# A change to a kernel

A Trainium2 kernel in raw Bass. Each change is traced through the code before it is run; then its result is given, and at the end why.

## The inputs

From the reference program:

~~~python
kernel_name = 'mk_sandwich_d2_jaxref_r8_8ca83f'
~~~

The reference program's inputs, by name, type and shape:

~~~text
L0_attn_hidden_states: float32 [16, 512, 128]
L0_attn_Wq: float32 [128, 128]
L0_attn_Wk: float32 [128, 128]
L0_attn_Wv: float32 [128, 128]
L0_attn_Wb: float32 [4, 128]
L0_attn_conv_q: float32 [128, 4]
L0_attn_conv_k: float32 [128, 4]
L0_attn_conv_v: float32 [128, 4]
L0_attn_fir_s: float32 [4, 32, 3]
L0_attn_fir_m: float32 [4, 32, 15]
L0_attn_fir_l: float32 [4, 32, 63]
L0_attn_gate_w: float32 [4, 5, 128]
L0_attn_gate_b: float32 [4, 5]
L0_attn_log_temp: float32 [4, 1]
L0_attn_eps_param: float32 [4, 1]
L0_attn_norm_w: float32 [32]
L0_attn_Wo: float32 [128, 128]
L0_ffn_g1: float32 [128]
L0_ffn_be1: float32 [128]
L0_ffn_mix_w: float32 [128, 128]
L0_ffn_mix_b: float32 [128]
L0_ffn_g2: float32 [128]
L0_ffn_be2: float32 [128]
L0_ffn_router_w: float32 [128, 8]
L0_ffn_w1: float32 [8, 128, 512]
L0_ffn_b1: float32 [8, 512]
L0_ffn_w2: float32 [8, 512, 128]
L0_ffn_b2: float32 [8, 128]
L1_attn_gamma: float32 [128]
L1_attn_wq: float32 [128, 128]
L1_attn_wk: float32 [128, 128]
L1_attn_wv: float32 [128, 128]
L1_attn_wa: float32 [128, 128]
L1_attn_wg: float32 [128, 128]
L1_attn_wo: float32 [128, 128]
L1_ffn_W1: float32 [128, 512]
L1_ffn_b1: float32 [512]
L1_ffn_quantum_phases: float32 [512]
L1_ffn_quantum_weights_real: float32 [512]
L1_ffn_quantum_weights_imag: float32 [512]
L1_ffn_W2: float32 [512, 128]
L1_ffn_b2: float32 [128]
~~~

## The kernel

This version passes the check below. Parts that the changes do not touch are left out, as marked.

~~~python
import concourse.bass as bass
from concourse import mybir
from contextlib import ExitStack
FP32 = mybir.dt.float32
ALU = mybir.AluOpType
ACT = mybir.ActivationFunctionType
AX = mybir.AxisListType
BATCH, SEQ, D = 16, 512, 128
P = 128
TPS = SEQ // P
NT = BATCH * TPS
H, DH = 4, 32
# ... lines 13 to 15 left out
TAPS = 4
# ... lines 17 to 19 left out
NGATE = 5
NE, FF = 8, 512
FC = FF // P
PADW = 2 * WIN + WIN - 1
class Chain:
    def __init__(self, eng, sem, turn=0, per_turn=0, start=0, waits=None):
        self.sem_of_waits = waits
        self.eng, self.sem, self.base, self.per_turn, self.n = eng, sem, turn * per_turn, per_turn, start
    def __call__(self, ins):
        self.n += 1
        ins.then_inc(self.sem, 1)
        self.eng.wait_ge(self.sem, self.base + self.n)
    def apart(self, ins):
        self(ins)
        self.eng.sem_inc(self.sem_of_waits, 1)
    def end(self):
        assert self.n == self.per_turn, (self.n, self.per_turn)
def wait_apart(eng, sem, value, waits):
    eng.wait_ge(sem, value)
    eng.sem_inc(waits, 1)
def tensors(nc, ctx, tag):
    ctx.callback(nc.all_engine_barrier)
    def sb(name, shape, dt=FP32):
        return ctx.enter_context(nc.sbuf_tensor(f"{tag}_{name}", shape, dt))
    def pb(name, shape, dt=FP32):
        return ctx.enter_context(nc.psum_tensor(f"{tag}_{name}", shape, dt))
    def sem(name):
        held = ctx.enter_context(nc.semaphore(f"{tag}_{name}"))
        ctx.callback(nc.gpsimd.sem_clear, held)
        return held
    return sb, pb, sem
def heads(ap):
    return ap.rearrange("p t (h d) -> p (t h) d", h=H)
def flat(ap):
    return ap.rearrange("p t d -> p (t d)")
def nth(i, u, n, of, side=2):
    return i * (side * of) + (side * n + u + 1)
def one(ap):
    return ap.rearrange("p a n -> p (a n)")
def over(ap, n):
    return ap.unsqueeze(2).to_broadcast([ap.shape[0], ap.shape[1], n])
def row_norm(dve, src, dst, mv, rstd):
    for t in range(TPS):
        ins = dve.tensor_scalar(dst[t], src[t], mv[:, t, 0:1], rstd[:, t:t + 1], ALU.subtract, ALU.mult)
    return ins
def tiles_of(ap):
    return [ap[:, t, :] for t in range(TPS)]
def pair_stats(dve, link, srcs, st, mv, ready):
    for u in range(len(srcs)):
        for t, x in enumerate(srcs[u]()):
            ins = dve.bn_stats(st[u][:, t, :], x)
        link.apart(ins)
        for t in range(TPS):
            ins = dve.bn_aggr(mv[u][:, t, :], st[u][:, t, :])
        ins.then_inc(ready, 1)
def row_stats(dve, link, x, st, mv):
    for t in range(TPS):
        ins = dve.bn_stats(st[:, t, :], x[:, t, :])
        if t == TPS - 1:
            link.apart(ins)
    for t in range(TPS):
        last = dve.bn_aggr(mv[:, t, :], st[:, t, :])
    return last
def delta_inputs(nc, x, w, scr, res):
    with ExitStack() as ctx:
        sb, pb, sem = tensors(nc, ctx, "di")
        two = lambda name, shape: [sb(f"{name}{u}", shape) for u in range(2)]
        wq, wk, wv = (sb(n, [D, D]) for n in ("wq", "wk", "wv"))
        wg = sb("wg", [D, H * NGATE + H])
        taps = sb("taps", [D, 3, TAPS])
        gate_b = sb("gate_b", [P, H * NGATE])
        log_temp = sb("log_temp", [P, H])
        mhalf = sb("mhalf", [P, H * TPS])
        lower = sb("lower", [P, CH])
        upper = sb("upper", [P, CH])
        zrow = sb("zrow", [P, D])
        st, mv, rstd = two("st", [P, TPS, 6]), two("mv", [P, TPS, 2]), two("rstd", [P, TPS])
        xn, xnT = two("xn", [P, TPS, D]), two("xnT", [D, SEQ])
        conv = [two(f"conv{n}", [D, SEQ]) for n in range(3)]
        kact, vact = two("kact", [D, SEQ]), two("vact", [D, SEQ])
# ... lines 100 to 106 stand in the diff
        am, at = two("am", [P, H, TPS, CH]), two("at", [P, H, TPS, CH])
        TAP = (1, 0, 2)
        A = [pb(f"A{u}", [P, 4, 512]) for u in range(2)]
        loaded, consts, x_first, x_rest, x_in, stored, zst, lt, own = (
            sem(n) for n in ("loaded", "consts", "x_first", "x_rest", "x_in", "stored", "zst", "lt", "own"))
# ... lines 112 to 121 stand in the diff
        PAIRS = BATCH // 2
        STORES = 7 * 2
        CONSTS = 6 + 2 * CPT + 1 + H
        SS = 128
        per_head = lambda ap: ap.rearrange("p (g d) -> p g d", d=DH)
        @block.sync
        def _(sp):
            sp.dma_start(X[:, 0:2 * TPS, :], x[0:2, :, :].rearrange("b (t p) d -> p (b t) d", p=P)).then_inc(x_first, 16)
            sp.dma_start(X[:, 2 * TPS:, :], x[2:, :, :].rearrange("b (t p) d -> p (b t) d", p=P)).then_inc(x_rest, 16)
            sp.wait_ge(consts, 1)
            sp.dma_start(scr["xs"].rearrange("(p a) d -> p a d", p=P), zrow[:, :].unsqueeze(1).to_broadcast([P, NTL + DEEP, D])).then_inc(zst, 16)
            for b in range(BATCH):
                sp.dma_start(scr["v"][b, 0:WIN, :], zrow[0:WIN, :]).then_inc(zst, 16)
            sp.wait_ge(x_first, 16)
            sp.sem_inc(x_in, 1)
            sp.wait_ge(x_rest, 16)
            sp.sem_inc(x_in, PAIRS - 1)
            with sp.Fori(0, PAIRS) as i:
                rows = lambda name, u: scr[name][bass.ds(2 * i + u, 1), :, :].rearrange("a p n -> (a p) n")
                for u in range(2):
                    sp.wait_ge(v_ready, nth(i, u, 0, 1))
                    sp.dma_start(scr["v"][bass.ds(2 * i + u, 1), WIN:WIN + SEQ, :].rearrange("a (t p) d -> p (a t) d", p=P), vt[u][:, :, :]).then_inc(stored, 16)
                for name, src, ready, n, of in (("vb", vb, vb_ready, 0, 1), ("k", kt, tok_ready, 0, 1), ("kb", kb, kb_ready, 0, 1)):
                    for u in range(2):
                        sp.wait_ge(ready, nth(i, u, n, of))
                        sp.dma_start(rows(name, u), flat(src[u][:, :, :])).then_inc(stored, 16)
                for u in range(2):
                    sp.wait_ge(act_ready, nth(i, u, 1, 3))
                    sp.dma_start(rows("qT", u), kq[u][:, 1, :]).then_inc(stored, 16)
                for u in range(2):
                    for name, src, ready in (("attnT", at, at_ready), ("A", am, am_ready)):
                        sp.wait_ge(ready, nth(i, u, 0, 1) + (2 if ready is at_ready else 0))
                        sp.dma_start(rows(name, u), src[u][:, :, :, :].rearrange("p h t c -> p (h t c)")).then_inc(stored, 16)
            sp.wait_ge(stored, 16 * STORES * (PAIRS + 1))
            sp.wait_ge(zst, 16 * (BATCH + 1))
        @block.gpsimd
        def _(pool):
            const = Chain(pool, consts)
            for dst, value in ((zrow, 0.0), (ident, 0.0), (lower, -1.0), (upper, 1.0), (mhalf, -0.5)):
                const(pool.memset(dst[:, :], value))
            const(pool.affine_select(out=ident[:, :], in_=ident[:, :], compare_op=ALU.not_equal, fill=1.0,
                                     base=0, pattern=[[-1, P]], channel_multiplier=1))
            for c in range(CPT):
                rows = slice(CH * c, CH * c + CH)
                const(pool.affine_select(out=lower[rows, :], in_=lower[rows, :], compare_op=ALU.is_gt, fill=0.0,
                                         base=0, pattern=[[-1, CH]], channel_multiplier=1))
                const(pool.affine_select(out=upper[rows, :], in_=upper[rows, :], compare_op=ALU.is_ge, fill=0.0,
                                         base=0, pattern=[[1, CH]], channel_multiplier=-1))
            const(pool.memset(head_of[:, :], 0.0))
            for h in range(H):
                const(pool.memset(head_of[h * DH:(h + 1) * DH, h:h + 1], 1.0))
            def norm_powers(i):
                for u in range(2):
                    wait_apart(pool, sums_ready, nth(i, u, 0, 1), pool_waits)
                    pool.tensor_scalar(rstd[u][:, :], mv[u][:, :, 1], 1e-5, None, ALU.add).then_inc(eps_added, 1)
# ... lines 177 to 185 stand in the diff
                for u in range(2):
                    pool.wait_ge(v_ready, nth(i, u, 0, 1))
                    pool.tensor_tensor(heads(vb[u][:, :, :]), heads(vt[u][:, :, :]), over(beta[u][:, :], DH), ALU.mult).then_inc(vb_ready, 1)
                for u in range(2):
                    pool.wait_ge(tok_ready, nth(i, u, 0, 1))
                    pool.tensor_tensor(heads(kb[u][:, :, :]), heads(kt[u][:, :, :]), over(beta[u][:, :], DH), ALU.mult).then_inc(kb_ready, 1)
                for u in range(2):
                    pool.wait_ge(ss_ready, nth(i, u, 1, 2))
                    pool.tensor_tensor(res["rq"][:, bass.ds((2 * i + u) * TPS, TPS), :], ss[u][:, 1, :].rearrange("p (t h) -> p t h", h=H),
                                       mhalf[:, :].rearrange("p (t h) -> p t h", h=H), ALU.pow).then_inc(rq_ready, 1)
                for u in range(2):
                    pool.wait_ge(masked, nth(i, u, 0, 1))
                    bt = beta[u][:, :].rearrange("p (t h) -> p h t", t=TPS).unsqueeze(3).to_broadcast([P, H, TPS, CH])
                    pool.tensor_tensor(am[u][:, :, :, :], am[u][:, :, :, :], bt, ALU.mult).then_inc(am_ready, 1)
            norm_powers(0)
            with pool.Fori(0, PAIRS - 1) as i:
                pair(i, True)
# ... lines 203 to 209 stand in the diff
                pair_stats(dve, link, [lambda: rows(i, 0), lambda: rows(i, 1)], st, mv, sums_ready)
                link.end()
            def norm(i):
                for u in range(2):
                    dve.wait_ge(rstd_ready, nth(i, u, 0, 1))
                    row_norm(dve, rows(i, u), tiles_of(xn[u]), mv[u], rstd[u]).then_inc(xn_ready, 1)
            def pair(i, more):
                link = Chain(dve, own, i, K, waits=dve_waits)
                for n in range(3):
                    for j in range(TAPS - 1):
                        s = TAPS - 1 - j
                        for u in range(2):
                            if j == 0:
                                dve.wait_ge(tap_done, nth(i, u, n, 3))
                            ins = dve.scalar_tensor_tensor(conv[n][u][:, s:], A[u][:, 1 + n, 0:SEQ - s], taps[:, TAP[n], j:j + 1],
                                                           conv[n][u][:, s:], ALU.mult, ALU.add)
                            if j == TAPS - 2:
# ... lines 227 to 232 stand in the diff
                            dve.tensor_tensor(res["logits"][:, bass.ds((2 * i + u) * TPS, TPS), :],
                                              A[u][:, 0, 0:96].rearrange("p (t g) -> p t g", t=TPS)[:, :, 0:20],
                                              gate_b[:, :].unsqueeze(1).to_broadcast([P, TPS, 20]), ALU.add).then_inc(logits_ready, 1)
# ... lines 236 to 248 stand in the diff
                    dve.wait_ge(gram_done, nth(i, u, 0, 1))
                    for dst, n, mask, ready in ((am, 0, lower, masked), (at, 1, upper, at_ready)):
                        m = mask[:, :].unsqueeze(1).unsqueeze(1).to_broadcast([P, H, TPS, CH])
                        src = A[u][:, :, 0:2 * TPS * CH].rearrange("p h (t n c) -> p h t n c", t=TPS, n=2)[:, :, :, n, :]
                        dve.tensor_tensor(dst[u][:, :, :, :], src, m, ALU.mult).then_inc(ready, 1)
                link.end()
            dve.wait_ge(loaded, 16 * 8)
            dve.wait_ge(consts, CONSTS)
            dve.wait_ge(x_in, 1)
            dve.sem_inc(at_ready, 2)
            sums(0)
            norm(0)
            with dve.Fori(0, PAIRS - 1) as i:
                pair(i, True)
            pair(PAIRS - 1, False)
        @block.scalar
        def _(act_e):
            for dst, src in ((wq, "wqT"), (wk, "wkT"), (wv, "wvT"), (wg, "gatesT")):
                act_e.dma_start(dst[:, :], w[src]).then_inc(loaded, 16)
            act_e.dma_start(taps[:, :, :], w["taps"]).then_inc(loaded, 16)
            act_e.dma_start(gate_b[:, :], w["gate_b"].partition_broadcast(P)).then_inc(loaded, 16)
            act_e.dma_start(log_temp[:, :], w["log_temp"].partition_broadcast(P)).then_inc(loaded, 16)
            act_e.dma_start(res["eps"][:, :], w["eps"].partition_broadcast(P)).then_inc(loaded, 16)
            act_e.sem_inc(stored, 16 * STORES)
            act_e.wait_ge(loaded, 16 * 8)
            act_e.activation(res["inv_temp"][:, :], log_temp[:, :], ACT.Exp, scale=-1.0).then_inc(lt, 1)
            def rows_by_channel(i):
                for u in range(2):
                    act_e.wait_ge(xT_done, nth(i, u, 0, 1))
                    act_e.activation(xnT[u][:, :], A[u][:, 0, :], ACT.Copy).then_inc(xnT_ready, 1)
            def pair(i, more):
                def started(n):
                    for u in range(2):
                        act_e.wait_ge(proj_done, nth(i, u, n, 3))
                        act_e.activation(conv[n][u][:, :], A[u][:, 1 + n, :], ACT.Copy, scale=taps[:, TAP[n], TAPS - 1:TAPS]).then_inc(tap_done, 1)
                def activated(n, dst):
                    for u in range(2):
                        act_e.wait_ge(conv_ready, nth(i, u, n, 3))
                        act_e.activation(dst[u], conv[n][u][:, :], ACT.Silu).then_inc(act_ready, 1)
                    if n < 2:
                        for u in range(2):
                            act_e.wait_ge(act_ready, nth(i, u, n, 3))
                            act_e.activation(sq[n][u][:, :], dst[u], ACT.Square).then_inc(sq_ready, 1)
                started(0)
                act_e.wait_ge(stored, (i + 1) * (16 * STORES))
                for u in range(2):
                    act_e.wait_ge(gates_done, nth(i, u, 0, 1))
                    act_e.activation(beta[u][:, :].rearrange("p (t h) -> p t h", t=TPS), A[u][:, 0, 0:96].rearrange("p (t g) -> p t g", t=TPS)[:, :, 20:24],
                                     ACT.Sigmoid).then_inc(beta_ready, 1)
                started(1)
# ... lines 299 to 304 stand in the diff
                    act_e.activation(flat(vt[u][:, :, :]), A[u][:, 3, :], ACT.Copy).then_inc(v_ready, 1)
                for u in range(2):
                    act_e.wait_ge(back_done, nth(i, u, 0, 1))
                    act_e.activation(kq[u][:, 0, :], A[u][:, 1, :], ACT.Copy).then_inc(back_ready, 1)
                if more:
                    rows_by_channel(i + 1)
            rows_by_channel(0)
            with act_e.Fori(0, PAIRS - 1) as i:
                pair(i, True)
            pair(PAIRS - 1, False)
        @block.tensor
        def _(pe):
            pe.wait_ge(loaded, 16 * 8)
            pe.wait_ge(consts, CONSTS)
            def rows_by_channel(i):
                for u in range(2):
                    pe.wait_ge(xn_ready, nth(i, u, 0, 1))
                    for t in range(TPS):
                        ins = pe.transpose(A[u][:, 0, t * P:(t + 1) * P], xn[u][:, t, :], ident[:, :])
                    ins.then_inc(xT_done, 1)
            def pair(i, more):
                for n, wt in enumerate((wk, wq, wv)):
                    for u in range(2):
                        if n == 0:
                            pe.wait_ge(xnT_ready, nth(i, u, 0, 1))
                            pe.wait_ge(at_ready, nth(i, u, 0, 1))
                        pe.matmul(A[u][:, 1 + n, :], wt[:, :], xnT[u][:, :], start=True, stop=True).then_inc(proj_done, 1)
                    if n == 0:
                        for u in range(2):
                            for t in range(TPS):
                                ins = pe.matmul(A[u][:, 0, t * 24:(t + 1) * 24], xnT[u][:, t * P:(t + 1) * P], wg[:, :], start=True, stop=True)
                            ins.then_inc(gates_done, 1)
                def rows_of(n, bank, src):
                    for u in range(2):
                        pe.wait_ge(act_ready, nth(i, u, n, 3))
                        for t in range(TPS):
                            ins = pe.transpose(A[u][:, bank, t * P:(t + 1) * P], src[u][:, t * P:(t + 1) * P], ident[:, :])
                        ins.then_inc(tok_done, 1)
                def squares_of(n):
                    for u in range(2):
                        pe.wait_ge(sq_ready, nth(i, u, n, 2))
                        if n == 0:
                            pe.wait_ge(logits_ready, nth(i, u, 0, 1))
                        else:
                            pe.wait_ge(ss_ready, nth(i, u, 0, 2))
                        for t in range(TPS):
                            at_ = SS + (n * TPS + t) * H
                            ins = pe.matmul(A[u][:, 0, at_:at_ + H], sq[n][u][:, t * P:(t + 1) * P], head_of[:, :], start=True, stop=True)
                        ins.then_inc(sums_done, 1)
                rows_of(0, 1, kact)
                squares_of(0)
                squares_of(1)
                rows_of(2, 3, vact)
                for u in range(2):
                    pe.wait_ge(tok_ready, nth(i, u, 0, 1))
                    for t in range(TPS):
                        ins = pe.transpose(A[u][:, 1, t * P:(t + 1) * P], kt[u][:, t, :], ident[:, :])
                    ins.then_inc(back_done, 1)
                if more:
# ... lines 364 to 369 stand in the diff
                    for t in range(TPS):
                        for c in range(CPT):
                            cols = slice(t * P + c * CH, t * P + (c + 1) * CH)
                            for h in range(H):
                                rows = slice(DH * h, DH * h + DH)
                                ins = pe.matmul(A[u][CH * c:CH * c + CH, h, t * 2 * CH:(t + 1) * 2 * CH],
                                                kq[u][rows, 0, cols], kq[u][rows, :, cols], start=True, stop=True)
                    ins.then_inc(gram_done, 1)
            rows_by_channel(0)
            with pe.Fori(0, PAIRS - 1) as i:
                pair(i, True)
            pair(PAIRS - 1, False)
def fir_and_inverses(nc, w, scr, res):
    with ExitStack() as ctx:
        sb, pb, sem = tensors(nc, ctx, "fi")
        NG = H * NGATE
        GC = 4
        F3 = len(FIRS)
        vwin = sb("vwin", [P, BATCH, NWIN, D])
        vst = [sb(f"vst{n}", [P, GC, P]) for n in range(2)]
        TB = 4
        toep = [sb(f"toep{n}", [P, GC * F3, WIN]) for n in range(TB)]
        tmp = [sb(f"tmp{n}", [P, 2, F3, WIN]) for n in range(2)]
        pw = sb("pw", [P, WIN, NG])
        pf = sb("pf", [P, H, F3, WIN])
        oc = sb("oc", [P, WIN, D])
        mx, sm = sb("mx", [P, NT * H]), sb("sm", [P, NT * H])
        gain = sb("gain", [P, H])
        GP = 2
        SHARE = BATCH // GP // 2
        first = {"pool": 0, "dve": SHARE}
        am = {e: [sb(f"am_{e}{m}", [P, CH, CH]) for m in range(2)] for e in ("pool", "dve")}
        um = {e: [sb(f"um_{e}{m}", [P, CH, CH]) for m in range(2)] for e in ("pool", "dve")}
        pr = {e: sb(f"pr_{e}", [P, CH * CH // 4 + CH]) for e in ("pool", "dve")}
        F = [pb(f"F{n}", [P, 2, 512]) for n in range(2)]
        win_in, own, pown, toep_in = sem("win_in"), sem("own"), sem("pown"), [sem(f"toep_in{n}") for n in range(TB)]
        down, fir_summed = sem("down"), sem("fir_summed")
        vst_ready, fir_done, fir_read, exps, prb, pw_out, pw_in, oc_out = (
            sem(n) for n in ("vst_ready", "fir_done", "fir_read", "exps", "prb", "pw_out", "pw_in", "oc_out"))
        mats_in = {e: [sem(f"mats_in_{e}{m}") for m in range(2)] for e in ("pool", "dve")}
        mats_out = {e: [sem(f"mats_out_{e}{m}") for m in range(2)] for e in ("pool", "dve")}
        solved = {e: sem(f"solved_{e}") for e in ("pool", "dve")}
        sub, pf_ready = sem("sub"), sem("pf_ready")
        pool_waits, dve_waits, pe_waits = sem("pool_waits"), sem("dve_waits"), sem("pe_waits")
        block = ctx.enter_context(nc.Block())
        L, PR, eps = res["logits"], res["probs"], res["eps"]
        L4 = L[:, :, :].rearrange("p t (h g) -> p (t h) g", h=H)
        P4 = PR[:, :, :].rearrange("p t (h g) -> p (t h) g", h=H)
        def matrices(eng, e, k):
            g = first[e] + k
            if k >= 2:
                eng.wait_ge(solved[e], k - 1)
            for b in range(GP):
                for c in range(CPT):
                    src = scr["A"][g * GP + b, c * CH:(c + 1) * CH, :].rearrange("i (x j) -> x i j", j=CH)
                    p0 = b * 64 + c * 16
                    eng.dma_start(am[e][k % 2][p0:p0 + 16, :, :], src).then_inc(mats_in[e][k % 2], 16)
        @block.sync
        def _(sp):
            matrices(sp, "dve", 0)
            for b in range(BATCH):
                sp.dma_start(vwin[:, b, :, :], bass.AP(tensor=scr["v"].tensor, offset=b * (SEQ + WIN) * D,
                                                       ap=[[D, P], [WIN * D, NWIN], [1, D]])).then_inc(win_in, 16)
            matrices(sp, "dve", 1)
            with sp.Fori(0, D // GC // TB) as i:
                for u in range(TB):
                    sp.wait_ge(fir_done, TB * i + u + 1)
                    rows = w["fir_pad"][bass.ds((TB * i + u) * (GC * F3), GC * F3), :]
                    src = bass.AP(tensor=rows.tensor, offset=rows.offset, ap=[[1, P], [PADW, GC * F3], [1, WIN]])
                    sp.dma_start(toep[u][:, :, :], src).then_inc(toep_in[u], 16)
            matrices(sp, "pool", 2)
            matrices(sp, "dve", 2)
            sp.wait_ge(fir_summed, D // GC)
            sp.dma_start(scr["ofir"].rearrange("b (j t) d -> (b j) t d", t=WIN), oc[:, :, :]).then_inc(oc_out, 16)
            matrices(sp, "pool", 3)
            matrices(sp, "dve", 3)
            sp.wait_ge(oc_out, 16)
        def solve(eng, e, chain, m, turn):
            A_, U, R = am[e][m], um[e][m], pr[e]
            wait_apart(eng, mats_out[e][m], 16 * (turn + 1), pool_waits if e == "pool" else dve_waits)
# ... lines 450 to 471 left out
        def _(dve):
# ... lines 473 to 480 left out
            dve.tensor_tensor(L4, L4, over(mx[:, :], NGATE), ALU.subtract).then_inc(sub, 1)
# ... lines 482 to 485 left out
            link(dve.reciprocal(sm[:, :], sm[:, :]))
            smh = sm[:, :].rearrange("p (t h) -> p t h", h=H)
            link(dve.tensor_tensor(smh, smh, gain[:, :].unsqueeze(1).to_broadcast([P, NT, H]), ALU.mult))
            link(dve.tensor_tensor(P4, P4, over(sm[:, :], NGATE), ALU.mult))
# ... lines 490 to 496 left out
            def solve_group(k):
                chain = Chain(dve, down, k, SOLVE, waits=dve_waits)
# ... lines 499 to 510 left out
            with dve.Fori(0, H) as h:
                with dve.Fori(0, DH // GC // 2) as k:
                    for u in range(2):
                        grp = h * (DH // GC) + k * 2 + u
# ... lines 515 to 565 left out
def delta_rule(nc, scr, res):
    with ExitStack() as ctx:
        sb, pb, sem = tensors(nc, ctx, "dr")
# ... lines 569 to 577 left out
        S = sb("S", [D, GB, D])
        diag = sb("diag", [D, D])
        PAIRS, PB = 2, GB // 2
# ... lines 581 to 583 left out
        consts, w_done, w_ready, state_zero, pe_waits = (sem(n) for n in ("consts", "w_done", "w_ready", "state_zero", "pe_waits"))
# ... lines 585 to 587 left out
        stored = [sem("stored0"), sem("stored1")]
# ... lines 589 to 607 left out
        def _(pool):
            const = Chain(pool, consts)
            const(pool.memset(diag[:, :], 0.0))
            for h in range(H):
                r = slice(h * DH, (h + 1) * DH)
                const(pool.memset(diag[r, r], 1.0))
        @block.tensor
        def _(pe):
            pe.sem_inc(o_done, TPS + 1)
            pe.sem_inc(w_done, 1)
            def w_part(g, m, b, c):
                if c == 0:
                    wait_apart(pe, w_ready, GB * g + b + 1, pe_waits)
                wait_apart(pe, w_done, CPT * (GB * g + b) + c + 1, pe_waits)
                r = slice(c * CH, (c + 1) * CH)
                for t in range(TPS):
                    for h in range(H):
                        hd = slice(h * DH, (h + 1) * DH)
                        ins = pe.matmul(UW[b % 2][hd, t, r], kb[m][b][r, t, hd], tT[m][b][r, h * TPS + t, :], start=True, stop=True)
                ins.then_inc(w_done, 1)
            def u_chunk(m, n):
                t, c = n // CPT, n % CPT
                r = slice(c * CH, (c + 1) * CH)
                for b in range(GB):
                    for h in range(H):
                        at_ = (b % PB) * D + h * DH
                        pe.matmul(W[b // PB][r, at_:at_ + DH], tT[m][b][r, h * TPS + t, :], vb[m][b][r, t, h * DH:(h + 1) * DH],
                                  start=(b % PB == 0 and h == 0), stop=False, skip_group_check=True)
            def chunk(g, m, n):
# ... lines 637 to 650 left out
                for k in range(PAIRS):
                    wait_apart(pe, ua_ready, g * NS + n * PAIRS + k + 1, pe_waits)
                    for b in range(PB * k, PB * (k + 1)):
                        for h in range(H):
                            hd = slice(h * DH, (h + 1) * DH)
                            ins = pe.matmul(SP_[k][hd, (b % PB) * DH:(b % PB + 1) * DH], kk[m][b][r, t, hd], us[r, b, t, hd],
                                            start=(n == 0 and b % PB == 0), stop=False, skip_group_check=True)
                    ins.then_inc(s_done, 1)
                for b in range(GB):
                    for h in range(H):
                        hd = slice(h * DH, (h + 1) * DH)
# ... lines 662 to 666 left out
            with pe.Fori(0, TURNS // 2) as j:
                for b in range(GB):
                    for c in range(CPT):
                        if b == c == 0:
                            wait_apart(pe, loads[0], LOADS * (j + 1), pe_waits)
                        w_part(2 * j, 0, b, c)
                for m in range(2):
# ... lines 674 to 677 left out
                    for n in range(CPS):
                        chunk(g, m, n)
                        if m == 0:
                            if n == 0:
                                wait_apart(pe, loads[1], LOADS * (j + 1), pe_waits)
                            w_part(g + 1, 1, n // CPT, n % CPT)
        @block.vector
        def _(dve):
            dve.wait_ge(consts, 1 + H)
            with dve.Fori(0, TURNS // 2) as j:
                for m in range(2):
                    g = 2 * j + m
                    dve.memset(S[:, :, :], 0.0).then_inc(state_zero, 1)
                    for n in range(CPS):
                        t, c = n // CPT, n % CPT
                        r = slice(c * CH, (c + 1) * CH)
                        two = lambda ap: ap.rearrange("p (b d) -> p b d", b=PB)
                        for k in range(PAIRS):
                            dve.wait_ge(ws_done, g * NS + n * PAIRS + k + 1)
                            dve.tensor_copy(us[r, PB * k:PB * (k + 1), t, :], two(W[k][r, 0:PB * D])).then_inc(ua_ready, 1)
                        for k in range(PAIRS):
                            dve.wait_ge(s_done, g * NS + n * PAIRS + k + 1)
                            state = SP_[k][:, 0:PB * DH].rearrange("p (b d) -> p b d", b=PB).unsqueeze(2).to_broadcast([D, PB, H, DH])
                            mask = diag[:, :].rearrange("p (h d) -> p h d", h=H).unsqueeze(1).to_broadcast([D, PB, H, DH])
# ... lines 702 to 704 left out
        def _(act_e):
            act_e.sem_inc(w_ready, 2)
            act_e.sem_inc(o_ready, 2)
            for m in range(2):
                act_e.sem_inc(stored[m], 16 * GB)
# ... lines 710 to 712 left out
            with act_e.Fori(0, TURNS // 2) as j:
                for b in range(GB):
                    w_out(2 * j, 0, b)
                for m in range(2):
                    g = 2 * j + m
                    for t in range(TPS):
                        act_e.wait_ge(stored[t % 2], (TPS // 2 * g + t // 2 + 1) * (16 * GB))
# ... lines 720 to 722 left out
                        for b in range(GB):
                            act_e.dma_start(scr["o"][bass.ds(g * GB + b, 1), :, t * D:(t + 1) * D].rearrange("a p n -> (a p) n"), oo[t % 2][:, b, :]).then_inc(stored[t % 2], 16)
                        if m == 0:
                            w_out(g + 1, 1, t)
            for m in range(2):
                act_e.wait_ge(stored[m], 16 * GB * (TPS // 2 * TURNS + 1))
def attention_output(nc, w, scr, res):
    U = 4
    with ExitStack() as ctx:
        sb, pb, sem = tensors(nc, ctx, "ao")
# ... lines 733 to 736 left out
        mhalf = sb("mhalf", [P, TPS * H])
        of, dl, vt = ([each(f"{n}{m}", [P, TPS, D]) for m in range(2)] for n in ("of", "dl", "vt"))
        o, t1, sq, h0, h1, c1 = (each(n, [P, TPS, D]) for n in ("o", "t1", "sq", "h0", "h1", "c1"))
        ss, rs = each("ss", [P, TPS * H]), each("rs", [P, TPS * H])
# ... lines 741 to 744 left out
        consts, loaded, wo_ready, mix_ready, stored, own, pown = (sem(n) for n in ("consts", "loaded", "wo_ready", "mix_ready", "stored", "own", "pown"))
        paths_in = [sem("paths_in0"), sem("paths_in1")]
        paths_used, gated, sum_ready, sq_ready, sums_ready, eps_added, r_ready, rows_ready, tp_done, xT_ready, pr_done, rp_done, x2_ready, x_added, bias_added = (
            sem(n) for n in ("paths_used", "gated", "sum_ready", "sq_ready", "sums_ready", "eps_added", "r_ready", "rows_ready", "tp_done", "xT_ready",
                             "pr_done", "rp_done", "x2_ready", "x_added", "bias_added"))
        pool_waits, dve_waits = sem("pool_waits"), sem("dve_waits")
# ... lines 751 to 756 left out
        def gate(b, k):
            g = PR[:, bass.ds(b * TPS, TPS), :].rearrange("p t (h g) -> p (t h) g", h=H)[:, :, k:k + 1]
            return g.to_broadcast([P, TPS * H, DH])
# ... lines 760 to 773 left out
        def _(pool):
            pool.memset(mhalf[:, :], -0.5).then_inc(consts, 1)
            pool.wait_ge(consts, 1)
            with pool.Fori(0, GROUPS // 2) as j:
                for m in range(2):
                    i = 2 * j + m
                    pool.wait_ge(paths_in[m], PATHS * (j + 1))
                    for u in range(U):
                        pool.wait_ge(sum_ready, nth(i, u, 0, 1, U))
                        pool.tensor_tensor(heads(t1[u][:, :, :]), heads(dl[m][u][:, :, :]), gate(U * i + u, 3), ALU.mult).then_inc(pown, 1)
                        pool.wait_ge(pown, nth(i, u, 0, 1, U))
                        pool.tensor_tensor(t1[u][:, :, :], t1[u][:, :, :], of[m][u][:, :, :], ALU.add).then_inc(gated, 1)
                    for n in range(NORMS):
                        for u in range(U):
                            src, dst, k, scale, eps = (ss[u][:, :], rs[u][:, :], TPS * H, 1.0 / DH, 1e-5) if n == 0 else (mv[u][:, :, 1], rstd[u][:, :], TPS, 1.0, 1e-5)
# ... lines 789 to 794 left out
                            pool.tensor_tensor(dst, dst, mhalf[:, 0:k], ALU.pow).then_inc(r_ready, 1)
        @block.vector
        def _(dve):
# ... lines 798 to 802 left out
            dve.sem_inc(stored, 16 * U)
            K = 5 + 3 * U + 2
            with dve.Fori(0, GROUPS // 2) as j:
                for m in range(2):
                    i = 2 * j + m
                    link = Chain(dve, own, i, K, waits=dve_waits)
# ... lines 809 to 816 left out
                    for u in range(U):
                        ins = dve.tensor_tensor(heads(o[u][:, :, :]), heads(vt[m][u][:, :, :]), gate(U * i + u, 4), ALU.mult)
# ... lines 819 to 822 left out
                    for u in range(U):
                        dve.wait_ge(sq_ready, nth(i, u, 0, 1, U))
                        dve.reduce_sum(ss[u][:, :], heads(sq[u][:, :, :]), axis=AX.X).then_inc(sums_ready, 1)
                    for u in range(U):
                        dve.wait_ge(r_ready, nth(i, u, 0, NORMS, U))
                        dve.tensor_tensor(heads(o[u][:, :, :]), heads(o[u][:, :, :]), over(rs[u][:, :], DH), ALU.mult).then_inc(rows_ready, 1)
# ... lines 829 to 839 left out
                    dve.wait_ge(stored, 16 * U * (i + 1))
# ... lines 841 to 866 left out
        def _(act_e):
            act_e.wait_ge(loaded, CONST)
            with act_e.Fori(0, GROUPS) as i:
                for u in range(U):
                    act_e.wait_ge(sum_ready, nth(i, u, 0, 1, U) + U)
                    act_e.activation(flat(sq[u][:, :, :]), flat(o[u][:, :, :]), ACT.Square).then_inc(sq_ready, 1)
# ... lines 873 to 880 left out
                for u in range(U):
                    act_e.dma_start(scr["c1"][bass.ds(U * i + u, 1), :, :].rearrange("a p n -> (a p) n"), flat(c1[u][:, :, :])).then_inc(stored, 16)
            act_e.wait_ge(stored, 16 * U * (GROUPS + 1))
# ... lines 884 to 908 left out
def route(nc, w, scr, res):
    with ExitStack() as ctx:
        sb, pb, sem = tensors(nc, ctx, "rt")
# ... lines 912 to 917 left out
        ones, before = sb("ones", [P, P]), sb("before", [P, P])
# ... lines 919 to 962 left out
        def _(dve):
            dve.wait_ge(consts, 4)
            link = Chain(dve, own)
            ov = lambda a: over(a[:, :], NE)
# ... lines 967 to 972 left out
            link(dve.reciprocal(sm[:, :], sm[:, :]))
            link(dve.tensor_tensor(E[:, :, :], E[:, :, :], ov(sm), ALU.mult))
            def first_of(vals, best, mask):
                link(dve.reduce_max(best, vals[:, :, :], axis=AX.X))
                link(dve.tensor_tensor(mask[:, :, :], vals[:, :, :], over(best, NE), ALU.is_lt))
# ... lines 978 to 1017 left out
        sb, pb, sem = tensors(nc, ctx, "ex")
# ... lines 1019 to 1141 left out
def gate_loop(nc, w, scr, res):
    with ExitStack() as ctx:
        sb, pb, sem = tensors(nc, ctx, "gl")
        two = lambda name, shape, dt=FP32: [sb(f"{name}{u}", shape, dt) for u in range(2)]
# ... lines 1146 to 1148 left out
        mhalf = sb("mhalf", [P, TPS])
        st, mv, rstd = two("st", [P, TPS, 6]), two("mv", [P, TPS, 2]), two("rstd", [P, TPS])
        f, h, o = (two(n, [P, TPS, D]) for n in ("f", "h", "o"))
        xT, k, a, sg, y = (two(n, [D, SEQ]) for n in ("xT", "k", "a", "sg", "y"))
        yk = [two(f"yk{m}", [P, TOPK, TPS, D]) for m in range(2)]
        sl = [two(f"sl{m}", [P, TOPK, TPS], I32) for m in range(2)]
# ... lines 1155 to 1158 left out
        pool_waits, dve_waits = sem("pool_waits"), sem("dve_waits")
# ... lines 1160 to 1172 left out
        def _(pool):
            pool.memset(mhalf[:, :], -0.5).then_inc(consts, 1)
# ... lines 1175 to 1185 left out
            def powers(i, n):
                for u in range(2):
# ... lines 1188 to 1190 left out
                    pool.tensor_tensor(rstd[u][:, :], rstd[u][:, :], mhalf[:, :], ALU.pow).then_inc(r_ready, 1)
            def pair(i, m, more):
                powers(i, 0)
                if more:
# ... lines 1195 to 1197 left out
                if more:
# ... lines 1199 to 1209 left out
        def _(dve):
# ... lines 1211 to 1213 left out
            K = 15
            with dve.Fori(0, PAIRS // 2) as j:
                for m in range(2):
                    i = 2 * j + m
                    link = Chain(dve, own, i, K, waits=dve_waits)
# ... lines 1219 to 1274 left out
            dve.wait_ge(own, K * PAIRS)
# ... lines 1276 to 1307 left out
def phase_ffn(nc, w, res, out):
# ... lines 1309 to 1314 left out
    with ExitStack() as ctx:
        sb, pb, sem = tensors(nc, ctx, "pf")
# ... lines 1317 to 1320 left out
        mhalf = sb("mhalf", [P, TPS])
# ... lines 1322 to 1326 left out
        bank = [[pb(f"bank{m}{u}", [P, SEQ]) for u in range(U)] for m in range(2)]
# ... lines 1328 to 1332 left out
        pool_waits, dve_waits = sem("pool_waits"), sem("dve_waits")
# ... lines 1334 to 1347 left out
        def _(pool):
            pool.memset(mhalf[:, :], -0.5).then_inc(consts, 1)
            pool.wait_ge(consts, 1)
            pool.sem_inc(x_ready, U)
            def powers(i, n):
                for u in range(U):
# ... lines 1354 to 1356 left out
                    pool.tensor_tensor(rstd[u][:, :], rstd[u][:, :], mhalf[:, :], ALU.pow).then_inc(r_ready, 1)
# ... lines 1358 to 1369 left out
        def _(dve):
# ... lines 1371 to 1392 left out
            K = 3 * U + FC
            with dve.Fori(0, GROUPS) as i:
                link = Chain(dve, own, i, K, waits=dve_waits)
# ... lines 1396 to 1466 left out
def build(nc, w, out):
    scr = {name: nc.dram_tensor(f"scratch_{name}", shape, FP32, kind="Internal").ap() for name, shape in (
        ("v", (BATCH, WIN + SEQ, D)), ("k", (BATCH, P, SEQ)), ("kb", (BATCH, P, SEQ)), ("vb", (BATCH, P, SEQ)), ("qT", (BATCH, D, SEQ)),
        ("A", (BATCH, P, SEQ)), ("attnT", (BATCH, P, SEQ)), ("T", (BATCH // 2, P, CH * CH)), ("probs", (BATCH * SEQ, H * NGATE)),
# ... lines 1471 to 1520 left out
~~~

## The check

Each version is built for the chip and then run in the instruction-level simulator with its race detector on. The run must end, and the outputs must be finite and agree with the reference within bounds. A version can fail by a data race, a semaphore race, a deadlock, NaN or inf, wrong values, a read of memory that it has not written, or a refusal by the build. The simulator fills memory that was never written with NaN and refuses most reads of bytes that still belong to an earlier tile.

## Change 1, to the kernel above

~~~diff
--- before.py
+++ after.py
@@ -100,7 +100,7 @@
         sq = [two(f"sq{n}", [D, SEQ]) for n in range(2)]
         head_of = sb("head_of", [D, H])
         ss = two("ss", [P, 2, TPS * H])
-        rn = two("rn", [P, TPS * H])
+        root, rn = two("root", [P, TPS * H]), two("rn", [P, TPS * H])
         kt, kb, vt, vb = (two(n, [P, TPS, D]) for n in ("kt", "kb", "vt", "vb"))
         kq = two("kq", [D, 2, SEQ])
         beta = two("beta", [P, TPS * H])
@@ -112,10 +112,10 @@
         ln_own, rq_ready = sem("ln_own"), sem("rq_ready")
         sums_ready, eps_added, rstd_ready, xn_ready, xT_done, xnT_ready, proj_done, gates_done = (
             sem(n) for n in ("sums_ready", "eps_added", "rstd_ready", "xn_ready", "xT_done", "xnT_ready", "proj_done", "gates_done"))
-        tap_done, conv_ready, act_ready, tok_done, sq_ready, ss_ready, ss_eps, rn_ready = (
-            sem(n) for n in ("tap_done", "conv_ready", "act_ready", "tok_done", "sq_ready", "ss_ready", "ss_eps", "rn_ready"))
-        v_ready, vb_ready, kb_ready, tok_ready, back_done, back_ready, beta_ready, gram_done, masked, at_ready, am_ready, sums_done, logits_ready = (
-            sem(n) for n in ("v_ready", "vb_ready", "kb_ready", "tok_ready", "back_done", "back_ready", "beta_ready", "gram_done", "masked", "at_ready", "am_ready", "sums_done", "logits_ready"))
+        tap_done, conv_ready, act_ready, tok_done, sq_ready, ss_ready = (
+            sem(n) for n in ("tap_done", "conv_ready", "act_ready", "tok_done", "sq_ready", "ss_ready"))
+        v_ready, vb_ready, kb_ready, tok_ready, back_done, back_ready, beta_ready, gram_done, masked, root_ready, at_ready, am_ready, sums_done, logits_ready = (
+            sem(n) for n in ("v_ready", "vb_ready", "kb_ready", "tok_ready", "back_done", "back_ready", "beta_ready", "gram_done", "masked", "root_ready", "at_ready", "am_ready", "sums_done", "logits_ready"))
         pool_waits, dve_waits, pe_waits = sem("pool_waits"), sem("dve_waits"), sem("pe_waits")
         block = ctx.enter_context(nc.Block())
         X, ident = res["x"], res["ident"]
@@ -177,9 +177,6 @@
                     pool.wait_ge(eps_added, nth(i, u, 0, 1))
                     pool.tensor_tensor(rstd[u][:, :], rstd[u][:, :], mhalf[:, 0:TPS], ALU.pow).then_inc(rstd_ready, 1)
             def pair(i, more):
-                for u in range(2):
-                    pool.wait_ge(ss_ready, nth(i, u, 0, 2))
-                    pool.tensor_tensor(rn[u][:, :], ss[u][:, 0, :], mhalf[:, :], ALU.pow).then_inc(rn_ready, 1)
                 if more:
                     norm_powers(i + 1)
                 pool.wait_ge(stored, (i + 1) * (16 * STORES))
@@ -203,7 +200,7 @@
             pair(PAIRS - 1, False)
         @block.vector
         def _(dve):
-            K = 3 * (TAPS - 2)
+            K = 3 * (TAPS - 2) + 1
             rows = lambda i, u: [one(X[:, bass.ds((2 * i + u) * TPS + t, 1), :]) for t in range(TPS)]
             def sums(i):
                 link = Chain(dve, ln_own, i, 2, waits=dve_waits)
@@ -227,6 +224,17 @@
                                 ins.then_inc(conv_ready, 1)
                         if j < TAPS - 2:
                             link(ins)
+                    if n == 1 and more:
+                        wait_apart(dve, x_in, i + 2, dve_waits)
+                        sums(i + 1)
+                    if n == 2:
+                        for u in range(2):
+                            dve.wait_ge(root_ready, nth(i, u, 0, 1))
+                            ins = dve.reciprocal(rn[u][:, :], root[u][:, :])
+                        link(ins)
+                        dve.wait_ge(stored, (i + 1) * (16 * STORES))
+                        for u in range(2):
+                            dve.tensor_tensor(heads(kt[u][:, :, :]), per_head(A[u][:, 1, :]), over(rn[u][:, :], DH), ALU.mult).then_inc(tok_ready, 1)
                     for u in range(2):
                         if n == 0:
                             dve.wait_ge(beta_ready, nth(i, u, 0, 1))
@@ -236,13 +244,6 @@
                         else:
                             dve.wait_ge(sums_done, nth(i, u, n - 1, 2))
                             dve.tensor_scalar(ss[u][:, n - 1, :], A[u][:, 0, SS + (n - 1) * TPS * H:SS + n * TPS * H], 1e-6, None, ALU.add).then_inc(ss_ready, 1)
-                if more:
-                    wait_apart(dve, x_in, i + 2, dve_waits)
-                    sums(i + 1)
-                dve.wait_ge(stored, (i + 1) * (16 * STORES))
-                for u in range(2):
-                    dve.wait_ge(rn_ready, nth(i, u, 0, 1))
-                    dve.tensor_tensor(heads(kt[u][:, :, :]), per_head(A[u][:, 1, :]), over(rn[u][:, :], DH), ALU.mult).then_inc(tok_ready, 1)
                 if more:
                     norm(i + 1)
                 for u in range(2):
@@ -299,6 +300,9 @@
                 activated(0, [kact[u][:, :] for u in range(2)])
                 started(2)
                 activated(1, [kq[u][:, 1, :] for u in range(2)])
+                for u in range(2):
+                    act_e.wait_ge(ss_ready, nth(i, u, 0, 2))
+                    act_e.activation(root[u][:, :], ss[u][:, 0, :], ACT.Sqrt).then_inc(root_ready, 1)
                 activated(2, [vact[u][:, :] for u in range(2)])
                 for u in range(2):
                     act_e.wait_ge(tok_done, nth(i, u, 1, 2))
@@ -364,6 +368,7 @@
                     rows_by_channel(i + 1)
                 for u in range(2):
                     wait_apart(pe, v_ready, nth(i, u, 0, 1), pe_waits)
+                    wait_apart(pe, ss_ready, nth(i, u, 1, 2), pe_waits)
                     if more:
                         wait_apart(pe, xnT_ready, nth(i + 1, u, 0, 1), pe_waits)
                     wait_apart(pe, back_ready, nth(i, u, 0, 1), pe_waits)
~~~

### Trace

1. The diff by hunk.
   - Buffers: `root` is added, two of [P, TPS*H] fp32.
   - Semaphores: `ss_eps` and `rn_ready` go, and `root_ready` comes.
   - Pool: the `pow` writing `rn`, with its `ss_ready` wait, goes.
   - Vector: K becomes 3 * (TAPS - 2) + 1.
   - Vector: `sums(i + 1)` moves into n == 1. The `kt` product and `stored` wait move into n == 2, ahead of the second `ss` write, preceded by `reciprocal(rn, root)` and a link.
   - Vector: the old block with `rn_ready` goes.
   - Scalar: a Sqrt of `ss[u][:, 0, :]` into `root`, between `activated(1)` and `activated(2)`.
   - Tensor: a `wait_apart` on `ss_ready` nth(i,u,1,2) before the gram matmuls.

2. Names and space. The shorter list unpacks six names from six; the longer has fourteen targets and fourteen strings. No printed line still uses `rn_ready` or `ss_eps`. `root` adds 2 * 16 * 4 = 128 bytes per partition, and the semaphore count falls by one. Nothing here stops the build.

3. Does the chain count close? `link(ins)` runs for j = 0 and 1 in each of three n, giving own values 1..6; the reciprocal link gives 7. It sits after the u loop, so it runs once. `link.end()` compares 7 with K = 3*2+1 = 7. Turn 1 starts at base 7 and turn 7 at 49. `sums` uses `ln_own` with its own count of 2. The count agrees.

4. Does the Vector/Scalar order form a cycle?
   - Vector in pair i: taps 0, logits, taps 1, sums(i+1), ss slot 0, taps 2, wait root, reciprocal, kt, ss slot 1, norm(i+1), masks.
   - Scalar: started(0), beta, started(1), activated(0), started(2), activated(1), Sqrt, activated(2).
   - Sqrt needs `ss_ready` at 4i+u+1, raised at Vector n = 1. That needs `sums_done` from `squares_of(0)`, which needs `sq_ready` from `activated(0)` and `logits_ready`, both earlier.
   - Taps 2 needs `tap_done` from `started(2)`, ahead of Sqrt. `activated(1)` needs `conv_ready` for n = 1, ahead of ss slot 0. `activated(2)` needs `conv_ready` for n = 2, raised before Vector waits on root.
   - ss slot 1 needs `squares_of(1)`, which needs `ss_ready` slot 0 and `sq_ready` from `activated(1)`.
   Every edge points backwards, so no cycle appears.

5. Counts at trips 0, 3 and 7. `nth` for `ss_ready` with of = 2 gives slot 0 values 4i+1, 4i+2 and slot 1 values 4i+3, 4i+4: 1..4, 13..16 and 29..32. Vector raises exactly these in that order. `root_ready` gives 2i+1, 2i+2, raised once per u on Scalar. The `x_in` wait is i+2: 2 at trip 0, 8 at trip 6; SP raises 1 and then 7. Trip 7 skips it because `more` is False.

6. Could the moved `stored` wait hang or be met by the wrong stores? It wants (i+1)*224; Scalar seeds 224 and each pair adds 14*16. At i = 3 it needs 896, the seed plus pairs 0..2. Pair 2's last stores need gram, masks and Pool's `am`, none needing Vector's pair 3. Pair 3's first store needs `v_ready` of pair 3, raised after Scalar itself has waited for the same 896. Increments of pair 3 cannot stand in for missing ones of pair 2.

7. Is bank 1 ready when `kt` is formed earlier? It reads `A[u][:, 1, :]`, written by `rows_of(0, 1, kact)`. No direct `tok_done` wait exists. Vector has waited `sums_done` for `squares_of(0)`, later in Tensor's stream, and the Trainium skill's TensorE page says MATMULs complete in program order. The next writer of bank 1, the back transpose, waits `tok_ready` of that u. Meanwhile Tensor may write banks 0 and 3, which are different banks. No overlap remains.

8. Bank 0 loses an old protection. The gram matmul with h = 0 writes `A[u][..., 0, ...]` columns 0..255, while ss slot 1 reads columns 144..159. Formerly `tok_ready`, through `back_ready`, came after that read; now it comes before. Can gram overtake the read? `wait_apart(pe, ss_ready, nth(i, u, 1, 2), pe_waits)` stands before gram for that u. The other bank 0 writer, `rows_by_channel(i + 1)`, writes all 512 columns; it waits `xn_ready` from norm(i+1), queued on Vector after both ss slot 1 reads. The Trainium skill gives Vector a strict FIFO queue. In the last pair only the new wait protects, and it is unconditional.

9. `rn` and `root`. `rn[0]`, `rn[1]` are written on Vector; the link after `rn[1]` waits on its completion, and by FIFO order `rn[0]` precedes it. The skill's warning that a same-engine read after write needs a semaphore is met by that link. `root` is read after `root_ready`; Scalar rewrites it in pair i+1 only after `ss_ready` raised later by Vector. ss slot 0 is rewritten after Vector has waited on `root_ready` of pair i. Each direction closes.

10. What did Pool's removed wait cover? `rn` is no longer Pool's. Pool now reaches `norm_powers(i + 1)` sooner, and it waits `sums_ready`. That bn_aggr is queued after norm(i), which reads rstd and mv, so rstd is free. mv rewritten by sums(i+1) was read by Pool before `rstd_ready(i)`, which norm(i) waited for. ss slot 1, read by Pool for `rq`, is rewritten in pair i+1 after `beta_ready`, behind Scalar's `stored` wait, behind the A store, behind `am_ready`, which Pool raises after `rq`. The earlier `kt` write stays behind the `stored` wait, which covers the k and kb stores; the back transposes reading old kt precede the previous gram. These hold.

11. Operands. Sqrt reads SBUF [P,16] fp32 and writes the same shape; reciprocal on Vector is the skill's advised route for an inverse root. ss is a sum of squares plus 1e-6, so sqrt is at least about 1e-3 and the reciprocal finite. The skill measures tens of ULP for sqrt, small against a tolerance. At most two plain waits stand before an added instruction (own, then stored), as at `sq_ready` and `logits_ready` on Tensor.

12. Weighing: no fault is certain on any schedule. The riskiest access is the gram write into bank 0 against the second ss read, closed by the new `ss_ready` wait; next is the unlinked-looking `kt` read, closed by `sums_done`. The forecast is a pass, with residual doubt over unprinted checks.

Verdict before the run: it passes the check (chance of passing: 88 in 100).

### Result

The version passed the check.

## Why change 1 passed

A near version failed with a data race:

~~~text
PsumBankConflict: PSUM bank conflict (core 0): PE WRITE(di_A0) and the earlier DVE READ(di_A0) both use PSUM bank 0, partitions 0-31, and nothing orders them: the earlier instruction is DVE instruction #443 and engine PE is only synchronized with DVE instructions through #442.
Prior Instruction I-606 : DVE TensorScalarPtr wait:S[di_sums_done]>=31 out=[dt.float32@di_ss0_set+16:[[32, 128], [1, 16]]] in=[dt.float32@di_A0_set+144:[[2048, 128], [1, 16]], 0.000001] op0=AluOpType.add reverse0=False op1=AluOpType.bypass reverse1=False apply_transpose=False is_tensor_scalar_addr=False is_scalar_tensor_tensor=False is_tensor_tensor_scan=False negate_second_output=False  update:S[di_ss_ready]++1
[cut]
~~~

From that version to this one:

~~~diff
--- before.py
+++ after.py
@@ -369,4 +369,5 @@
                 for u in range(2):
                     wait_apart(pe, v_ready, nth(i, u, 0, 1), pe_waits)
+                    wait_apart(pe, ss_ready, nth(i, u, 1, 2), pe_waits)
                     if more:
                         wait_apart(pe, xnT_ready, nth(i + 1, u, 0, 1), pe_waits)
~~~

The place most likely to break is PSUM bank 0 of `A[u]`. The change moves the `kt` product, which raises `tok_ready`, ahead of the second `ss` write, which reads `A[u][:, 0, ...]`. Before, `tok_ready` came after both such reads, and Tensor reached the gram matmuls only behind `pe.wait_ge(tok_ready, ...)`, so the reads were covered. Now `wait_apart(pe, ss_ready, nth(i, u, 1, 2), pe_waits)` covers them.

The near version lacks only that line. Its message names the Vector read at offset 144, which is SS + TPS*H = 128 + 16, waiting for `di_sums_done` >= 31. `nth(i, 0, 1, 2)` is 4i + 3, so i = 7, u = 0: the last pair. There `more` is False. In earlier pairs `xnT_ready` of pair i+1 also orders gram, because `norm(i + 1)` is queued after both reads.

Tensor was synchronized through #442 while the read is #443; likely #442 is the `kt` product of u = 1. The Tensor write is likely the gram with h = 0, c = 0.

The deciding rule, that two engines may not use one bank and quadrant unordered, is in the message and in the Trainium skill's PSUM page, which warns of a collision even at different columns. No chip run is shown.

The trace in hindsight. Step 8 decided it: it found that `tok_ready` no longer follows the second `ss` read, and that "In the last pair only the new wait protects". The near version's message confirms this, since 31 = 4*7 + 3.

Step 11 is loose on one point: the advised route takes Vector's reciprocal first and then a Sqrt, while this version takes the Sqrt first. The counts recompute: K = 7, `ss_ready` 29..32 at trip 7, and 896 for `stored` at i = 3.

Step 11 rested on a guess, since the tolerance is not printed when it calls the sqrt error "small against a tolerance". The pass settles that doubt for this check's inputs, and step 12's doubt over unprinted checks.

To carry over. When a signalling instruction is moved ahead of a PSUM read on the same engine, list every wait that relied on that signal to cover the read, and test the last trip apart, where a conditional wait may be all that hid the gap.
